# A change to a kernel

A Trainium2 kernel in Tile. Each change is traced through the code before it is run; then its result is given, and at the end why.

## The inputs

From the reference program:

~~~python
kernel_name = 'mk_cond_resid_d2_seqx_r2_b4e9fa'
~~~

The reference program's inputs, by name, type and shape:

~~~text
x: float32 [8, 512, 512]
cond_256: float32 [8, 128]
mask_SxS_bk1: bool [512, 512]
L0_cond_Wq: float32 [512, 512]
L0_cond_Wk: float32 [512, 512]
L0_cond_Wv: float32 [512, 512]
L0_cond_Wo: float32 [512, 512]
L0_cond_rms_scale: float32 [512]
L0_cond_Wc: float32 [1024, 128]
L0_cond_bc: float32 [1024]
L1_cond_q_right: float32 [4, 128]
L1_cond_spectral_gate: float32 [1, 1, 1, 128]
~~~

## The kernel

This version passes the check below.

~~~python
from contextlib import ExitStack
import concourse.bass as bass
import concourse.tile as tile
from concourse import mybir
from concourse._compat import with_exitstack
F32 = mybir.dt.float32
FR = mybir.dt.float32r
I32 = mybir.dt.int32
U8 = mybir.dt.uint8
AF = mybir.ActivationFunctionType
ALU = mybir.AluOpType
AX = mybir.AxisListType
PSUM = bass.MemoryType.PSUM
DRAM = bass.MemoryType.DRAM
B, S, E, P = 8, 512, 512, 128
H, D = 16, 32
NC = E // P
KL = 128
K0 = S - KL
SCALE = D ** -0.5
NEG = -1.0e30
def f32(ap):
    return ap.bitcast(F32)
def small_constants(nc, new, sb, ps, params, wb, mod, nm):
    cond, rms, wc, bc, qr, gate = params
    condT = sb.tile([P, B], F32, name="condT")
    nc.sync.dma_start(condT, cond)
    wcT = new("qh", "wcT", F32, (P, 2 * E))
    nc.sync.dma_start(wcT, wc)
    bcT = sb.tile([P, 8], F32, name="bcT")
    nc.sync.dma_start(bcT, bc)
    rmsT = sb.tile([P, NC], F32, name="rmsT")
    nc.sync.dma_start(rmsT, rms)
    qrT = sb.tile([P, 4], F32, name="qrT")
    nc.sync.dma_start(qrT, qr)
    gateT = sb.tile([P, 1], F32, name="gateT")
    nc.sync.dma_start(gateT, gate)
    sl = sb.tile([P, B], F32, name="sl")
    nc.scalar.activation(sl, condT, AF.Exp, scale=-1.0)
    nc.vector.tensor_scalar_add(sl, sl, 1.0)
    nc.vector.reciprocal(sl, sl)
    nc.vector.tensor_mul(sl, sl, condT)
    pm = ps.tile([P, 8, B], F32, name="pm", tag="pp")
    for j in range(8):
        nc.tensor.matmul(pm[:, j, :], wcT[:, j * P:(j + 1) * P], sl, start=True, stop=True)
    nc.vector.tensor_tensor(mod, pm, bcT.unsqueeze(2).to_broadcast([P, 8, B]), ALU.add)
    nc.vector.tensor_scalar(wb, mod[:, 4:8, :], -1.0, -1.0, ALU.mult, ALU.add)
    nc.vector.tensor_tensor(wb, wb, rmsT.unsqueeze(2).to_broadcast([P, NC, B]), ALU.mult)
    sq = sb.tile([P, B], F32, name="sqq")
    nn = sb.tile([P, 2], F32, name="nn")
    nc.vector.tensor_mul(sq, condT, condT)
    nc.vector.tensor_reduce(nn[:, 0:1], sq, AX.X, ALU.add)
    sq2 = sb.tile([P, 4], F32, name="sq2")
    nc.vector.tensor_mul(sq2, qrT, qrT)
    nc.vector.tensor_reduce(nn[:, 1:2], sq2, AX.X, ALU.add)
    nc.vector.tensor_scalar_add(nn, nn, 1.0e-8)
    rn = sb.tile([P, 2], F32, name="rn")
    tn = sb.tile([P, 2], F32, name="tn")
    nc.scalar.activation(rn, nn, AF.Ln)
    nc.scalar.activation(rn, rn, AF.Exp, scale=-0.5)
    for _ in range(2):
        nc.vector.tensor_mul(tn, rn, rn)
        nc.vector.tensor_mul(tn, tn, nn)
        nc.vector.tensor_scalar(tn, tn, -0.5, 1.5, ALU.mult, ALU.add)
        nc.vector.tensor_mul(rn, rn, tn)
    ql = sb.tile([P, 2, 4], F32, name="ql4")
    qq = sb.tile([P, 2, 4], F32, name="qr4")
    nc.vector.tensor_scalar(ql[:, 0, :], condT[:, 0:4], rn[:, 0:1], None, ALU.mult)
    nc.vector.tensor_scalar(ql[:, 1, :], ql[:, 0, :], -1.0, None, ALU.mult)
    nc.vector.tensor_scalar(qq[:, 0, :], qrT, rn[:, 1:2], None, ALU.mult)
    nc.vector.tensor_scalar(qq[:, 0, :], qq[:, 0, :], gateT, None, ALU.mult)
    nc.vector.tensor_scalar(qq[:, 1, :], qq[:, 0, :], -1.0, None, ALU.mult)
    left = [[(0, 0), (1, 1), (2, 1), (3, 1)], [(1, 0), (0, 0), (3, 1), (2, 0)],
            [(2, 0), (3, 0), (0, 0), (1, 1)], [(3, 0), (2, 1), (1, 0), (0, 0)]]
    right = [[(0, 0), (1, 0), (2, 0), (3, 0)], [(1, 1), (0, 0), (3, 1), (2, 0)],
             [(2, 1), (3, 0), (0, 0), (1, 1)], [(3, 1), (2, 1), (1, 0), (0, 0)]]
    lm = sb.tile([P, 4, 4], F32, name="lm")
    rm = sb.tile([P, 4, 4], F32, name="rm")
    for i in range(4):
        for j in range(4):
            c, s = left[i][j]
            nc.vector.tensor_copy(lm[:, i, j:j + 1], ql[:, s, c:c + 1])
            c, s = right[i][j]
            nc.vector.tensor_copy(rm[:, i, j:j + 1], qq[:, s, c:c + 1])
    tm = sb.tile([P, 4, 4], F32, name="tm")
    for k in range(4):
        dst = nm if k == 0 else tm
        nc.vector.tensor_tensor(dst, lm[:, :, k:k + 1].to_broadcast([P, 4, 4]),
                                rm[:, k:k + 1, :].to_broadcast([P, 4, 4]), ALU.mult)
        if k:
            nc.vector.tensor_add(nm, nm, tm)
    for i in range(4):
        nc.vector.tensor_scalar_add(nm[:, i, i:i + 1], nm[:, i, i:i + 1], 1.0)
@with_exitstack
def tile_kernel(ctx, tc, xT, xk, cond, mask, wq, wk, wv, wo, rms, wc, bc, qr, gate, cst, hot, yT):
    nc = tc.nc
    nc.scalar.preload_act_table_set("natural_log_exp_and_others")
    cs = ctx.enter_context(tc.tile_pool(name="cs", bufs=1))
    fi = cs.tile([1, 1], I32, name="fi")
    consts = cs.tile([P, 2 * P + 1], F32, name="consts")
    nc.sync.dma_start(consts, cst)
    ident, iota = consts[:, 0:P], consts[:, P:2 * P + 1]
    ones = cs.tile([P, P], F32, name="ones")
    nc.vector.memset(ones, 1.0)
    eps = cs.tile([P, 1], F32, name="eps")
    nc.vector.memset(eps, 1.0e-6)
    wb = cs.tile([P, NC, B], F32, name="wb")
    mod = cs.tile([P, 8, B], F32, name="mod")
    nm = cs.tile([P, 4, 4], F32, name="nm")
    shared = (ident, ones, eps, wb, mod, nm)
    params = (cond, rms, wc, bc, qr, gate)
    narrow_path(tc, xT, xk, mask, wq, wk, wv, wo, iota, hot, params, yT, shared, fi)
    wide = nc.values_load(fi[0:1, 0:1], min_val=0, max_val=1 << 26)
    with tc.If(wide > 0):
        wide_path(tc, xT, mask, wq, wk, wv, wo, yT, shared)
def read_mask(nc, new, sb, ps, mask, iota, ident, ones, fi, sel, deadb):
    m0 = new("mt", "m0", U8)
    mc = sb.tile([P, 1], U8, name="mc")
    nc.sync.dma_start(m0[:, K0:S], mask[0:1, K0:S].to_broadcast([P, KL]))
    nc.sync.dma_start(mc, mask[0:1, K0:S].rearrange("o t -> t o"))
    m0f = new("nw2", "m0f")
    nc.vector.tensor_copy(deadb, m0[:, K0:S])
    livec = sb.tile([P, 1], F32, name="livec")
    nc.vector.tensor_copy(livec, mc)
    fl = sb.tile([P, 4], F32, name="fl")
    nc.vector.tensor_reduce(fl[:, 2:3], deadb, AX.X, ALU.min)
    nc.vector.tensor_scalar(deadb, deadb, fl[:, 2:3], None, ALU.subtract)
    nc.vector.tensor_scalar(livec, livec, fl[:, 2:3], -1.0, ALU.subtract, ALU.mult)
    nc.vector.tensor_scalar(livec, livec, 1.0, None, ALU.add)
    lv = new("nw", "lv", F32, (P, KL))
    nc.vector.tensor_scalar(lv, deadb, -1.0, 1.0, ALU.mult, ALU.add)
    nc.vector.tensor_mul(lv, lv, iota[:, 0:P])
    nc.vector.tensor_reduce(fl[:, 3:4], lv, AX.X, ALU.max)
    oh = sb.tile([P, 1], F32, name="oh")
    nc.vector.tensor_mul(oh, livec, iota[:, P:P + 1])
    nc.vector.tensor_tensor(oh, oh, fl[:, 3:4], ALU.is_equal)
    nc.vector.tensor_scalar(sel, ident, livec, None, ALU.mult)
    nc.vector.scalar_tensor_tensor(sel, deadb, oh, sel, ALU.mult, ALU.add)
    def flag():
        mk = new("nw2", "mk", U8, (P, NC, S))
        nc.sync.dma_start(mk, mask.rearrange("(c p) t -> p c t", p=P))
        nc.sync.dma_start(m0[:, 0:K0], mask[0:1, 0:K0].to_broadcast([P, K0]))
        nc.vector.tensor_copy(m0f[:, 0:K0], m0[:, 0:K0])
        nc.vector.tensor_reduce(fl[:, 1:2], m0f[:, 0:K0], AX.X, ALU.add)
        nc.vector.tensor_scalar(fl[:, 2:3], fl[:, 2:3], float(K0), None, ALU.add)
        nc.vector.tensor_tensor(fl[:, 2:3], fl[:, 2:3], fl[:, 1:2], ALU.subtract)
        for c in range(NC):
            df = new("nw", f"df{c}")
            nc.vector.tensor_tensor(df, mk[:, c, :], m0, ALU.not_equal)
            nc.vector.tensor_reduce(fl[:, 0:1], df, AX.X, ALU.add)
            nc.vector.tensor_add(fl[:, 2:3], fl[:, 2:3], fl[:, 0:1])
        pf = ps.tile([1, 1], F32, name="pf", tag="pp")
        nc.tensor.matmul(pf, fl[:, 2:3], ones[:, 0:1], start=True, stop=True)
        nc.vector.tensor_copy(fi, pf)
    return flag
def finish_rstd(nc, ps, ssq, v, r, ones, eps, eng):
    pss = ps.tile([P, S], F32, name="pss", tag="pp")
    nc.tensor.matmul(pss, ones, ssq, start=True, stop=True)
    nc.scalar.activation(v, pss, AF.Identity, bias=eps, scale=1.0 / E)
    nc.scalar.activation(r, v, AF.Ln)
    nc.scalar.activation(r, r, AF.Exp, scale=-0.5)
    eng.tensor_tensor(v, v, r, ALU.mult)
    eng.tensor_tensor(v, v, r, ALU.mult)
    eng.tensor_scalar(v, v, -0.5, 1.5, ALU.mult, ALU.add)
    eng.tensor_tensor(r, r, v, ALU.mult)
def finish_x1(nc, o, r, x, b, c, wb, mod):
    nc.vector.tensor_tensor(o, o, r, ALU.mult)
    nc.scalar.activation(o, o, AF.Identity, bias=mod[:, c, b:b + 1], scale=wb[:, c, b:b + 1])
    nc.gpsimd.tensor_tensor(o, o, x, ALU.add)
def finish_y(nc, y, x1, b, i, nm, yT):
    nc.scalar.activation(y, x1[0], AF.Copy, scale=nm[:, i, 0:1])
    for j in range(1, NC):
        nc.vector.scalar_tensor_tensor(y, x1[j], nm[:, i, j:j + 1], y, ALU.mult, ALU.add)
    nc.sync.dma_start(yT[b, :, i, :], y)
def narrow_path(tc, xT, xk, mask, wq, wk, wv, wo, iota, hot, params, yT, shared, fi):
    nc = tc.nc
    ident, ones, eps, wb, mod, nm = shared
    with ExitStack() as ctx:
        keep = ctx.enter_context(tc.tile_pool(name="keep", bufs=1))
        sb = ctx.enter_context(tc.tile_pool(name="sb", bufs=1))
        dr = ctx.enter_context(tc.tile_pool(name="dr", bufs=1, space=DRAM))
        ps = ctx.enter_context(tc.tile_pool(name="ps", bufs=2, space=PSUM))
        BUFS = {"raw": 2, "a": 12, "wq": 16, "qh": 2, "ql": 1, "xh": 6, "xl": 6, "o": 8, "p": 6, "y": 2,
                "nw": 2, "nw2": 2, "v": 2, "xres": 1, "mt": 1, "mx": 2, "ss": 1, "rstd": 1}
        def new(tag, name, dt=F32, shape=(P, S)):
            return sb.tile(list(shape), dt, name=name, tag=tag, bufs=BUFS[tag])
        qst = [keep.tile([P, 4, 2, S], FR, name=f"qst{i}") for i in range(2)]
        kst = [keep.tile([P, 4, 2, KL], FR, name=f"kst{i}") for i in range(2)]
        kbd = [keep.tile([P, 2, 4, KL], FR, name=f"kbd{i}") for i in range(2)]
        sel = keep.tile([P, P], F32, name="sel")
        deadb = keep.tile([P, KL], F32, name="deadb")
        kd = [dr.tile([B, 2, P, 2, KL], F32, name=f"kd{i}") for i in range(2)]
        vd = dr.tile([B, P, E], F32, name="vd")
        split = {}
        flag = read_mask(nc, new, keep, ps, mask, iota, ident, ones, fi, sel, deadb)
        def load_split(key, w, tag, engs):
            split[key] = ([], [])
            for c in range(NC):
                if c % 2 == 0:
                    raw = new("raw", f"raw_{key}{c}", F32, (P, 2, E))
                    nc.sync.dma_start(raw, w[:, c:c + 2, :])
                h = new(tag, f"{key}h{c}", FR)
                l = new(tag, f"{key}l{c}", FR)
                nc.scalar.copy(h, raw[:, c % 2, :])
                engs[c % len(engs)].tensor_tensor(l, raw[:, c % 2, :], f32(h), ALU.subtract)
                split[key][0].append(h)
                split[key][1].append(l)
        GB = 4
        xr = {}
        xks = {}
        def load_xk(g):
            for i in range(GB):
                xr[g, i] = new("o", f"xr{g}{i}")
                nc.sync.dma_start(xr[g, i], xk[g * GB + i])
        def gather(g):
            for e in range(NC):
                h = new("xh", f"xkh{g}{e}", FR, (P, GB, KL))
                l = new("xl", f"xkl{g}{e}", FR, (P, GB, KL))
                pg = ps.tile([P, GB, KL], F32, name=f"pg{g}{e}", tag="pp")
                for i in range(GB):
                    nc.tensor.matmul(pg[:, i, :], xr[g, i][:, e * P:(e + 1) * P], sel, start=True, stop=True)
                nc.scalar.copy(h, pg)
                nc.vector.tensor_tensor(l, pg, f32(h), ALU.subtract)
                xks[g, e] = (h, l)
        def passes(key, x, e):
            (h, l), (xh, xl) = (split[key][0][e], split[key][1][e]), x
            return (h, xh), (l, xh), (h, xl)
        def key_chunk(g, c):
            if True:
                pk = ps.tile([P, GB, KL], F32, name=f"pk{g}{c}", tag="pm" if c % 2 else "ps")
                for e in range(NC):
                    for n, (w, x) in enumerate(passes("k", xks[g, e], e)):
                        nc.tensor.matmul(pk, w[:, c * P:(c + 1) * P], x,
                                         start=(e == 0 and n == 0), stop=(e == NC - 1 and n == 2))
                kh = new("p", f"kh{g}{c}", FR, (P, GB, KL))
                kl = new("p", f"kl{g}{c}", FR, (P, GB, KL))
                nc.scalar.copy(kh, pk)
                nc.vector.tensor_tensor(kl, pk, f32(kh), ALU.subtract)
                for n, t in enumerate((kh, kl)):
                    nc.sync.dma_start(kd[n][g * GB:(g + 1) * GB, c // 2, :, c % 2, :].rearrange("b p t -> p b t"), f32(t))
        def value_part(g, i):
            if True:
                pv = ps.tile([P, E], F32, name=f"pv{g}{i}", tag="pp")
                for e in range(NC):
                    for n, (w, x) in enumerate(passes("v", xks[g, e], e)):
                        nc.tensor.matmul(pv, x[:, i, :], w,
                                         start=(e == 0 and n == 0), stop=(e == NC - 1 and n == 2))
                vs = new("y", f"vs{g}{i}")
                nc.scalar.copy(vs, pv)
                nc.sync.dma_start(vd[g * GB + i], vs)
        load_xk(0)
        load_split("k", wk, "a", [nc.gpsimd, nc.vector])
        gather(0)
        for c in range(NC):
            key_chunk(0, c)
        load_split("v", wv, "wq", [nc.gpsimd, nc.vector])
        for i in range(GB):
            value_part(0, i)
        load_xk(1)
        hotf = new("qh", "hotf", F32, (8, 8 * KL))
        hotr = new("qh", "hotr", FR, (8, 8 * KL))
        biasr = new("rstd", "biasr", FR, (1, KL))
        nc.sync.dma_start(hotf, hot)
        nc.scalar.copy(hotr, hotf)
        nc.scalar.activation(biasr, deadb[0:1, :], AF.Copy, scale=NEG)
        for i in range(2):
            nc.gpsimd.memset(f32(kbd[i]), 0.0)
            nc.sync.dma_start(f32(qst[i][104:105]).rearrange("p h c (k t) -> p (h c k) t", t=P),
                              ones[0:1, :].unsqueeze(1).to_broadcast([1, 8 * NC, P]))
            nc.sync.dma_start(f32(kst[i][96:104]).rearrange("p h c k -> p (h c k)"), f32(hotr))
            nc.sync.dma_start(f32(kst[i][104:105]).rearrange("p h c k -> p (h c) k"),
                              f32(biasr).unsqueeze(1).to_broadcast([1, 8, KL]))
        gather(1)
        load_split("q", wq, "wq", [nc.gpsimd, nc.vector])
        NS = B * NC
        x_split, q_pair, q_max, p_of, v_of, a_of, o_of, ssum, x_res, rs = {}, {}, {}, {}, {}, {}, {}, {}, {}, {}
        po_of = {}
        def split_x(b, e0):
            raw = new("raw", f"xraw{b}_{e0}", F32, (P, 2, S))
            nc.sync.dma_start(raw, xT[b, :, e0:e0 + 2, :])
            for e in (e0, e0 + 1):
                early = b == 0 and e0
                h = new("a" if early else "xh", f"xh{b}_{e}", FR)
                l = new("a" if early else "xl", f"xl{b}_{e}", FR)
                nc.scalar.copy(h, raw[:, e - e0, :])
                nc.gpsimd.tensor_tensor(l, raw[:, e - e0, :], f32(h), ALU.subtract)
                x_split[b, e] = (h, l)
        def load_keys(p):
            b, i = p // 2, p % 2
            for n, src in enumerate((0, 0, 1)):
                nc.sync.dma_start(f32(kst[i][32 * n:32 * n + 32]).rearrange("d h c t -> d h (c t)"),
                                  kd[src][b, i].rearrange("(h d) c t -> d h (c t)", d=D))
        def load_diagonals(p):
            b, i = p // 2, p % 2
            for h in range(4):
                nc.sync.dma_start(f32(kbd[i][32 * h:32 * h + 32, :, h, :]), kd[0][b, i, 32 * h:32 * h + 32])
        def load_values(b):
            v_of[b] = new("v", f"v{b}")
            nc.sync.dma_start(v_of[b], vd[b])
        def q_ops(g):
            b, c = divmod(g, NC)
            p, cc = divmod(g, 2)
            if cc == 0:
                q_pair[p] = (new("qh", f"qh{p}", FR, (P, 2, S)), new("ql", f"ql{p}", FR, (P, 2, S)))
            pq = ps.tile([P, S], F32, name=f"pq{g}", tag="pp")
            def mm(e, n):
                w, x = passes("q", x_split[b, e], e)[n]
                nc.tensor.matmul(pq, w[:, c * P:(c + 1) * P], x,
                                 start=(e == 0 and n == 0), stop=(e == NC - 1 and n == 2))
            def end():
                qh, ql = q_pair[p]
                nc.scalar.copy(qh[:, cc, :], pq)
                nc.vector.tensor_tensor(ql[:, cc, :], pq, f32(qh[:, cc, :]), ALU.subtract)
            return [lambda e=e, n=n: mm(e, n) for e in range(NC) for n in range(3)] + [end]
        def stack_q(p):
            qh, ql = q_pair[p]
            for n, t in enumerate((qh, ql, qh)):
                for h in range(4):
                    nc.sync.dma_start(f32(qst[p % 2][32 * n:32 * n + 32, h, :, :]), f32(t[32 * h:32 * h + 32, :, :]))
        def max_ops(g):
            p, cc = divmod(g, 2)
            if cc == 0:
                q_max[p] = new("mx", f"mx{p}", F32, (P, NC, 4, 2))
            mx = q_max[p]
            def one(sc):
                pm = ps.tile([P, 4, KL], F32, name=f"pm{g}_{sc}", tag="pm")
                nc.tensor.matmul(pm, q_pair[p][0][:, cc, sc * P:(sc + 1) * P], kbd[p % 2][:, cc, :, :],
                                 start=True, stop=True)
                nc.vector.tensor_reduce(mx[:, sc, :, cc], pm, AX.X, ALU.max)
            return [lambda sc=sc: one(sc) for sc in range(NC)]
        def stack_max(p):
            mx = q_max[p]
            pt = ps.tile([8, S], F32, name=f"pt{p}", tag="pm")
            for sc in range(NC):
                nc.tensor.transpose(pt[:, sc * P:(sc + 1) * P], mx[:, sc].rearrange("p h c -> p (h c)"), ident)
            mt = new("mt", f"mt{p}", FR, (8, S))
            nc.scalar.copy(mt, pt)
            nc.sync.dma_start(f32(qst[p % 2][96:104]).rearrange("p h c s -> p (h c) s"),
                              f32(mt).unsqueeze(1).to_broadcast([8, 8, S]))
        def st_ops(g):
            p, cc = divmod(g, 2)
            p_of[g] = []
            def one(h):
                pst = ps.tile([P, S], F32, name=f"pst{g}_{h}", tag="ps")
                nc.tensor.matmul(pst, kst[p % 2][0:105, h, cc, :], qst[p % 2][0:105, h, cc, :],
                                 start=True, stop=True)
                pr = new("p", f"p{g}_{h}")
                nc.scalar.activation(pr, pst, AF.Exp, scale=SCALE)
                p_of[g].append(pr)
            return [lambda h=h: one(h) for h in range(4)]
        def av(g):
            b, c = divmod(g, NC)
            pav = ps.tile([P, S], F32, name=f"pav{g}", tag="pav", bufs=1)
            psm = ps.tile([P, S], F32, name=f"psm{g}", tag="psm", bufs=1)
            for h in (3, 2, 1, 0):
                nc.tensor.matmul(psm[32 * h:32 * h + 32, :], ones[:, 0:32], p_of[g][h], start=True, stop=True,
                                 tile_position=(0, 32 * h))
            for h in (3, 2, 1, 0):
                nc.tensor.matmul(pav[32 * h:32 * h + 32, :], v_of[b][:, c * P + 32 * h:c * P + 32 * h + 32],
                                 p_of[g][h], start=True, stop=True, tile_position=(0, 32 * h))
            r = new("nw", f"r{g}")
            t = new("nw2", f"t{g}")
            nc.scalar.activation(r, psm, AF.Ln)
            nc.scalar.activation(r, r, AF.Exp, scale=-1.0)
            nc.vector.tensor_tensor(t, psm, r, ALU.mult)
            nc.vector.scalar_tensor_tensor(r, t, 2.0, r, ALU.subtract, ALU.mult)
            nc.vector.tensor_tensor(t, pav, r, ALU.mult)
            ah = new("a", f"ah{g}", FR)
            al = new("a", f"al{g}", FR)
            nc.gpsimd.tensor_scalar(ah, t, 1.0, 0.0, ALU.mult, ALU.add)
            nc.gpsimd.tensor_tensor(al, t, f32(ah), ALU.subtract)
            a_of[g] = (ah, al)
        def wo_mm(b, oc, e, n):
            if (b, oc) not in po_of:
                tag = "pp" if b < B - 1 or oc > 1 else "pm"
                po_of[b, oc] = ps.tile([P, S], F32, name=f"po{b}_{oc}", tag=tag)
            w, a = passes("o", a_of[b * NC + e], e)[n]
            nc.tensor.matmul(po_of[b, oc], w[:, oc * P:(oc + 1) * P], a,
                             start=(e == 0 and n == 0), stop=(e == NC - 1 and n == 2))
        def wo_end(b, oc):
            po = po_of[b, oc]
            o = o_of[b, oc] = new("o", f"o{b}_{oc}")
            nc.scalar.copy(o, po)
            if oc == 0:
                ssum[b] = new("ss", f"ss{b}")
                nc.scalar.activation(ssum[b], po, AF.Square)
            else:
                q = new("nw", f"sq{b}_{oc}")
                nc.scalar.activation(q, po, AF.Square)
                nc.gpsimd.tensor_tensor(ssum[b], ssum[b], q, ALU.add)
        def wo_ops(b, oc):
            return ([lambda e=e, n=n: wo_mm(b, oc, e, n) for e in range(NC) for n in range(3)]
                    + [lambda: wo_end(b, oc)])
        def rstd_of(b):
            rs[b] = new("rstd", f"rstd{b}")
            finish_rstd(nc, ps, ssum[b], new("nw", f"v{b}"), rs[b], ones, eps,
                        nc.gpsimd if b < B - 1 else nc.vector)
        def load_res(b, c):
            t = new("xres", f"xres{b}_{c}", F32, (P, 2, S))
            nc.sync.dma_start(t, xT[b, :, c:c + 2, :])
            x_res[b, c], x_res[b, c + 1] = t[:, 0, :], t[:, 1, :]
        def x1(b, c):
            finish_x1(nc, o_of[b, c], rs[b], x_res[b, c], b, c, wb, mod)
        def y_out(b, i):
            finish_y(nc, new("y", f"y{b}_{i}"), [o_of[b, c] for c in range(NC)], b, i, nm, yT)
        def spread(streams):
            at = []
            for k, (ops, lo, hi) in enumerate(streams):
                for n, op in enumerate(ops):
                    at.append((lo + (hi - lo) * (n + 0.5) / len(ops), k, n, op))
            for _, _, _, op in sorted(at, key=lambda t: t[:3]):
                op()
        def at_batch(g, lag):
            b, i = divmod(g - lag, NC)
            return (b, i) if 0 <= b < B else (None, i)
        split_x(0, 0)
        split_x(0, 2)
        for g in range(-4, NS + 12):
            st = []
            pr, odd = divmod(g, 2)
            if g < 0:
                st.append(([lambda: key_chunk(1, g + 4)], 0.0, 0.3))
                st.append(([lambda: value_part(1, g + 4)], 0.3, 1.0))
            if g == -1:
                st.append(([flag, lambda: small_constants(nc, new, keep, ps, params, wb, mod, nm)], 0.9, 1.0))
            if g == 0:
                st.append(([lambda: load_split("o", wo, "wq", [nc.gpsimd, nc.vector])], 0.0, 0.2))
            if 0 <= g - 1 < NS:
                st.append(([lambda: av(g - 1)], 0.0, 0.1))
            if not odd and 0 <= pr + 2 < NS // 2:
                st.append(([lambda: load_diagonals(pr + 2)], 0.0, 0.05))
            if not odd and 0 <= pr + 1 < NS // 2:
                st.append(([lambda: load_keys(pr + 1)], 0.0, 0.05))
            if odd and 0 <= pr + 1 < NS // 2:
                st.append(([lambda: stack_max(pr + 1)], 0.0, 0.1))
            if 0 <= g + 4 < NS:
                st.append((q_ops(g + 4), 0.05, 0.6))
            b, i = at_batch(g, -5)
            if b is not None and i == 0 and b > 0:
                st.append(([lambda e=e: split_x(b, e) for e in (0, 2)], 0.0, 0.7))
            b2, i = at_batch(g, -1)
            if b2 is not None and i == 0:
                st.append(([lambda: load_values(b2)], 0.5, 0.6))
            if odd and 0 <= pr + 2 < NS // 2:
                st.append(([lambda: stack_q(pr + 2)], 1.0, 1.0))
            if 0 <= g < NS:
                st.append((st_ops(g), 0.05, 0.95))
            if 0 <= g + 3 < NS:
                st.append((max_ops(g + 3), 0.1, 1.0))
            b3, i3 = at_batch(g, 5)
            if b3 is not None:
                st.append((wo_ops(b3, i3), 0.4, 1.0))
            b4, i4 = at_batch(g, 9)
            if b4 is not None:
                ops = {0: [lambda: load_res(b4, 0), lambda: rstd_of(b4), lambda: x1(b4, 0), lambda: x1(b4, 1),
                           lambda: load_res(b4, 2)],
                       1: [lambda: x1(b4, 2), lambda: x1(b4, 3), lambda: y_out(b4, 0)],
                       2: [lambda: y_out(b4, 1), lambda: y_out(b4, 2)],
                       3: [lambda: y_out(b4, 3)]}[i4]
                st.append((ops, 0.0, 0.9))
            spread(st)
def wide_path(tc, xT, mask, wq, wk, wv, wo, yT, shared):
    nc = tc.nc
    ident, ones, eps, wb, mod, nm = shared
    with ExitStack() as ctx:
        sb = ctx.enter_context(tc.tile_pool(name="wsb", bufs=1))
        ps = ctx.enter_context(tc.tile_pool(name="wps", bufs=2, space=PSUM))
        w = {}
        for key, src in (("q", wq), ("k", wk), ("v", wv), ("o", wo)):
            w[key] = sb.tile([P, NC, E], F32, name=f"w_{key}")
            nc.sync.dma_start(w[key], src)
        mk = sb.tile([P, NC, S], U8, name="wmk")
        nc.sync.dma_start(mk, mask.rearrange("(c p) t -> p c t", p=P))
        mb = sb.tile([P, NC, S], F32, name="wmb")
        nc.vector.tensor_copy(mb, mk)
        nc.vector.tensor_scalar(mb, mb, NEG, None, ALU.mult)
        for b in range(B):
            x = sb.tile([P, NC, S], F32, name=f"wx{b}", tag="wx")
            nc.sync.dma_start(x, xT[b])
            qk = {}
            for key in ("q", "k"):
                t = qk[key] = sb.tile([P, NC, S], F32, name=f"w{key}T{b}", tag=f"w{key}T")
                for c in range(NC):
                    pp = ps.tile([P, S], F32, name=f"wp{key}{b}{c}", tag="pp")
                    for e in range(NC):
                        nc.tensor.matmul(pp, w[key][:, e, c * P:(c + 1) * P], x[:, e, :],
                                         start=(e == 0), stop=(e == NC - 1))
                    nc.scalar.copy(t[:, c, :], pp)
            v = sb.tile([P, NC, E], F32, name=f"wv{b}", tag="wvv")
            for c in range(NC):
                pp = ps.tile([P, E], F32, name=f"wpv{b}{c}", tag="pp")
                for e in range(NC):
                    nc.tensor.matmul(pp, x[:, e, c * P:(c + 1) * P], w["v"][:, e, :],
                                     start=(e == 0), stop=(e == NC - 1))
                nc.scalar.copy(v[:, c, :], pp)
            a = sb.tile([P, NC, S], F32, name=f"wa{b}", tag="wa")
            for h in range(H):
                c, r0 = h // 4, 32 * (h % 4)
                pt = sb.tile([P, NC, S], F32, name=f"wpt{b}{h}", tag="wpt", bufs=2)
                for sc in range(NC):
                    pss = ps.tile([P, S], F32, name=f"wps{b}{h}{sc}", tag="pm")
                    nc.tensor.matmul(pss, qk["q"][r0:r0 + 32, c, sc * P:(sc + 1) * P], qk["k"][r0:r0 + 32, c, :],
                                     start=True, stop=True, tile_position=(r0, 0))
                    s = sb.tile([P, S], F32, name=f"ws{b}{h}{sc}", tag="ws", bufs=2)
                    nc.vector.scalar_tensor_tensor(s, pss, SCALE, mb[:, sc, :], ALU.mult, ALU.add)
                    st = sb.tile([P, 3], F32, name=f"wst{b}{h}{sc}", tag="wst", bufs=2)
                    nc.vector.tensor_reduce(st[:, 0:1], s, AX.X, ALU.max)
                    nc.vector.tensor_scalar(st[:, 1:2], st[:, 0:1], 0.1 * NEG, -1.0, ALU.max, ALU.mult)
                    nc.scalar.activation(s, s, AF.Exp, bias=st[:, 1:2])
                    nc.vector.tensor_reduce(st[:, 2:3], s, AX.X, ALU.add)
                    nc.vector.reciprocal(st[:, 2:3], st[:, 2:3])
                    nc.vector.tensor_scalar(s, s, st[:, 2:3], -1.0, ALU.mult, ALU.mult)
                    ptr = ps.tile([P, NC, P], F32, name=f"wptr{b}{h}{sc}", tag="ps")
                    for kc in range(NC):
                        nc.tensor.transpose(ptr[:, kc, :], s[:, kc * P:(kc + 1) * P], ident)
                    nc.scalar.copy(pt[:, :, sc * P:(sc + 1) * P], ptr)
                pav = ps.tile([32, S], F32, name=f"wpav{b}{h}", tag="pav", bufs=1)
                for kc in range(NC):
                    nc.tensor.matmul(pav, v[:, kc, 32 * h:32 * h + 32], pt[:, kc, :],
                                     start=(kc == 0), stop=(kc == NC - 1))
                ah = sb.tile([32, S], F32, name=f"wah{b}{h}", tag="wah", bufs=2)
                nc.scalar.copy(ah, pav)
                nc.sync.dma_start(a[r0:r0 + 32, c, :], ah)
            ss = sb.tile([P, S], F32, name=f"wss{b}", tag="wss")
            os = []
            for oc in range(NC):
                pp = ps.tile([P, S], F32, name=f"wpo{b}{oc}", tag="pp")
                for e in range(NC):
                    nc.tensor.matmul(pp, w["o"][:, e, oc * P:(oc + 1) * P], a[:, e, :],
                                     start=(e == 0), stop=(e == NC - 1))
                o = sb.tile([P, S], F32, name=f"wo{b}{oc}", tag="wo", bufs=4)
                nc.scalar.copy(o, pp)
                os.append(o)
                if oc == 0:
                    nc.scalar.activation(ss, o, AF.Square)
                else:
                    q = sb.tile([P, S], F32, name=f"wsq{b}{oc}", tag="wsq")
                    nc.scalar.activation(q, o, AF.Square)
                    nc.vector.tensor_add(ss, ss, q)
            v = sb.tile([P, S], F32, name=f"wms{b}", tag="wsq")
            r = sb.tile([P, S], F32, name=f"wr{b}", tag="wr")
            finish_rstd(nc, ps, ss, v, r, ones, eps, nc.vector)
            for c in range(NC):
                finish_x1(nc, os[c], r, x[:, c, :], b, c, wb, mod)
            for i in range(NC):
                finish_y(nc, sb.tile([P, S], F32, name=f"wy{b}{i}", tag="wy", bufs=2), os, b, i, nm, yT)
def kernel(x, cond_256, mask_SxS_bk1, L0_cond_Wq, L0_cond_Wk, L0_cond_Wv, L0_cond_Wo, L0_cond_rms_scale,
           L0_cond_Wc, L0_cond_bc, L1_cond_q_right, L1_cond_spectral_gate):
    import numpy as np
    import concourse.bacc as bacc
    from concourse.bass_utils import run_bass_kernel_spmd
    def lay(w):
        return np.asarray(w).T.reshape(NC, P, E).transpose(1, 0, 2)
    x = np.asarray(x)
    cst = np.zeros((P, 2 * P + 1), np.float32)
    cst[:, 0:P] = np.eye(P)
    cst[:, P:2 * P] = np.arange(1, P + 1)
    cst[:, 2 * P] = np.arange(1, P + 1)
    hot = np.zeros((8, 8, KL), np.float32)
    hot[np.arange(8), np.arange(8)] = -1.0
    host = {
        "xT": x.transpose(0, 2, 1).reshape(B, NC, P, S).transpose(0, 2, 1, 3),
        "xk": x[:, K0:, :],
        "cond": np.asarray(cond_256).T,
        "mask": np.asarray(mask_SxS_bk1),
        "wq": lay(L0_cond_Wq),
        "wk": lay(L0_cond_Wk),
        "wv": lay(L0_cond_Wv),
        "wo": lay(L0_cond_Wo),
        "rms": np.asarray(L0_cond_rms_scale).reshape(NC, P).T,
        "wc": np.asarray(L0_cond_Wc).T,
        "bc": np.asarray(L0_cond_bc).reshape(8, P).T,
        "qr": np.asarray(L1_cond_q_right).T,
        "gate": np.asarray(L1_cond_spectral_gate).reshape(1, P).T,
        "cst": cst,
        "hot": hot.reshape(8, 8 * KL),
    }
    nc = bacc.Bacc("TRN2", target_bir_lowering=False, num_devices=1)
    arrays, args = {}, []
    for name, a in host.items():
        a = np.ascontiguousarray(a)
        arrays[f"in_{name}"] = a
        args.append(nc.dram_tensor(f"in_{name}", a.shape, mybir.dt.from_np(a.dtype), kind="ExternalInput").ap())
    args.append(nc.dram_tensor("out_y", (B, P, NC, S), F32, kind="ExternalOutput").ap())
    with tile.TileContext(nc, schedule_with_timeline_sim=True) as tc:
        tile_kernel(tc, *args)
    r = run_bass_kernel_spmd(nc, [arrays], core_ids=[0])
    y = np.asarray(r.results[0]["out_y"])
    return y.transpose(0, 3, 2, 1).reshape(B, S, E)
~~~

## The check

Each version is built for the chip and then run in the instruction-level simulator with its race detector on. The run must end, and the outputs must be finite and agree with the reference within bounds. A version can fail by a data race, a semaphore race, a deadlock, NaN or inf, wrong values, a read of memory that it has not written, or a refusal by the build. The simulator fills memory that was never written with NaN and refuses most reads of bytes that still belong to an earlier tile. Tile gives a tile its slot at its first write; tiles of one tag take their slots in the order in which the code first writes them, while other ready work may be reordered; a deadlock over slots is found when the kernel is built.

## Change 1, to the kernel above

~~~diff
--- before.py
+++ after.py
@@ -192,6 +192,7 @@
         kd = [dr.tile([B, 2, P, 2, KL], F32, name=f"kd{i}") for i in range(2)]
         vd = dr.tile([B, P, E], F32, name="vd")
         split = {}
+        ctx.enter_context(tc.manual_schedule(engines={mybir.EngineType.PE}))
         flag = read_mask(nc, new, keep, ps, mask, iota, ident, ones, fi, sel, deadb)
         def load_split(key, w, tag, engs):
             split[key] = ([], [])
@@ -210,12 +211,17 @@
         xks = {}
         def load_xk(g):
             for i in range(GB):
-                xr[g, i] = new("o", f"xr{g}{i}")
+                if g == 0:
+                    xr[g, i] = new("o", f"xr{g}{i}")
+                else:
+                    if i % 2 == 0:
+                        t = new("qh", f"xr{g}{i}", F32, (P, 2, E))
+                    xr[g, i] = t[:, i % 2, :]
                 nc.sync.dma_start(xr[g, i], xk[g * GB + i])
         def gather(g):
             for e in range(NC):
-                h = new("xh", f"xkh{g}{e}", FR, (P, GB, KL))
-                l = new("xl", f"xkl{g}{e}", FR, (P, GB, KL))
+                h = new("o" if g else "xh", f"xkh{g}{e}", FR, (P, GB, KL))
+                l = new("o" if g else "xl", f"xkl{g}{e}", FR, (P, GB, KL))
                 pg = ps.tile([P, GB, KL], F32, name=f"pg{g}{e}", tag="pp")
                 for i in range(GB):
                     nc.tensor.matmul(pg[:, i, :], xr[g, i][:, e * P:(e + 1) * P], sel, start=True, stop=True)
@@ -251,27 +257,10 @@
         load_xk(0)
         load_split("k", wk, "a", [nc.gpsimd, nc.vector])
         gather(0)
+        load_xk(1)
+        load_split("q", wq, "wq", [nc.gpsimd, nc.vector])
         for c in range(NC):
             key_chunk(0, c)
-        load_split("v", wv, "wq", [nc.gpsimd, nc.vector])
-        for i in range(GB):
-            value_part(0, i)
-        load_xk(1)
-        hotf = new("qh", "hotf", F32, (8, 8 * KL))
-        hotr = new("qh", "hotr", FR, (8, 8 * KL))
-        biasr = new("rstd", "biasr", FR, (1, KL))
-        nc.sync.dma_start(hotf, hot)
-        nc.scalar.copy(hotr, hotf)
-        nc.scalar.activation(biasr, deadb[0:1, :], AF.Copy, scale=NEG)
-        for i in range(2):
-            nc.gpsimd.memset(f32(kbd[i]), 0.0)
-            nc.sync.dma_start(f32(qst[i][104:105]).rearrange("p h c (k t) -> p (h c k) t", t=P),
-                              ones[0:1, :].unsqueeze(1).to_broadcast([1, 8 * NC, P]))
-            nc.sync.dma_start(f32(kst[i][96:104]).rearrange("p h c k -> p (h c k)"), f32(hotr))
-            nc.sync.dma_start(f32(kst[i][104:105]).rearrange("p h c k -> p (h c) k"),
-                              f32(biasr).unsqueeze(1).to_broadcast([1, 8, KL]))
-        gather(1)
-        load_split("q", wq, "wq", [nc.gpsimd, nc.vector])
         NS = B * NC
         x_split, q_pair, q_max, p_of, v_of, a_of, o_of, ssum, x_res, rs = {}, {}, {}, {}, {}, {}, {}, {}, {}, {}
         po_of = {}
@@ -413,52 +402,110 @@
         def at_batch(g, lag):
             b, i = divmod(g - lag, NC)
             return (b, i) if 0 <= b < B else (None, i)
-        split_x(0, 0)
-        split_x(0, 2)
-        for g in range(-4, NS + 12):
+        def last_rows():
+            hotf = new("ql", "hotf", F32, (8, 8 * KL))
+            hotr = new("xres", "hotr", FR, (8, 8 * KL))
+            biasr = new("rstd", "biasr", FR, (1, KL))
+            nc.sync.dma_start(hotf, hot)
+            nc.scalar.copy(hotr, hotf)
+            nc.scalar.activation(biasr, deadb[0:1, :], AF.Copy, scale=NEG)
+            for i in range(2):
+                nc.gpsimd.memset(f32(kbd[i]), 0.0)
+                nc.sync.dma_start(f32(qst[i][104:105]).rearrange("p h c (k t) -> p (h c k) t", t=P),
+                                  ones[0:1, :].unsqueeze(1).to_broadcast([1, 8 * NC, P]))
+                nc.sync.dma_start(f32(kst[i][96:104]).rearrange("p h c k -> p (h c k)"), f32(hotr))
+                nc.sync.dma_start(f32(kst[i][104:105]).rearrange("p h c k -> p (h c) k"),
+                                  f32(biasr).unsqueeze(1).to_broadcast([1, 8, KL]))
+        def last_batch():
+            b = B - 1
+            xs = []
+            for c in (0, 2):
+                load_res(b, c)
+            for oc in range(NC):
+                for n in range(3):
+                    wo_mm(b, oc, NC - 1, n)
+            pss = ps.tile([P, S], F32, name=f"pss{b}", tag="ps")
+            for oc in range(NC):
+                po = po_of[b, oc]
+                q = new("nw" if oc % 2 else "nw2", f"sq{b}_{oc}")
+                nc.scalar.activation(q, po, AF.Square)
+                nc.tensor.matmul(pss, ones, q, start=(oc == 0), stop=(oc == NC - 1))
+                o_of[b, oc] = new("xh", f"o{b}_{oc}")
+                nc.vector.tensor_copy(o_of[b, oc], po)
+            v, r = new("nw", f"v{b}"), new("rstd", f"rstd{b}")
+            nc.scalar.activation(v, pss, AF.Identity, bias=eps, scale=1.0 / E)
+            nc.scalar.activation(r, v, AF.Ln)
+            nc.scalar.activation(r, r, AF.Exp, scale=-0.5)
+            nc.vector.tensor_tensor(v, v, r, ALU.mult)
+            nc.vector.scalar_tensor_tensor(v, v, -0.5, r, ALU.mult, ALU.mult)
+            nc.vector.scalar_tensor_tensor(r, v, 1.5, r, ALU.add, ALU.mult)
+            rs[b] = r
+            for c in range(NC):
+                x1(b, c)
+            for i in range(NC):
+                y_out(b, i)
+        for g in range(-3, NS + 1):
             st = []
             pr, odd = divmod(g, 2)
-            if g < 0:
-                st.append(([lambda: key_chunk(1, g + 4)], 0.0, 0.3))
-                st.append(([lambda: value_part(1, g + 4)], 0.3, 1.0))
-            if g == -1:
-                st.append(([flag, lambda: small_constants(nc, new, keep, ps, params, wb, mod, nm)], 0.9, 1.0))
+            if g == -3:
+                split_x(0, 0)
+                split_x(0, 2)
+                load_split("v", wv, "wq", [nc.gpsimd, nc.vector])
+                last_rows()
+            if -3 <= g < 0:
+                st.append(([lambda i=i: value_part(0, i) for i in ((0, 1), (2,), (3,))[g + 3]], 0.2, 0.8))
+                st.append(([(lambda: gather(1)) if g == -3 else (lambda: None)]
+                           + [lambda c=c: key_chunk(1, c) for c in ((0,), (1,), (2, 3))[g + 3]], 0.2, 1.0))
+            if 0 <= g < 4:
+                st.append(([lambda: value_part(1, g)], 0.4, 1.0))
             if g == 0:
+                st.append(([lambda: small_constants(nc, new, keep, ps, params, wb, mod, nm)], 0.9, 1.0))
+            if g == -2:
+                st.append(([flag], 0.9, 1.0))
+            if g == 4:
                 st.append(([lambda: load_split("o", wo, "wq", [nc.gpsimd, nc.vector])], 0.0, 0.2))
             if 0 <= g - 1 < NS:
                 st.append(([lambda: av(g - 1)], 0.0, 0.1))
-            if not odd and 0 <= pr + 2 < NS // 2:
+            if odd and 0 <= pr + 2 < NS // 2:
                 st.append(([lambda: load_diagonals(pr + 2)], 0.0, 0.05))
             if not odd and 0 <= pr + 1 < NS // 2:
                 st.append(([lambda: load_keys(pr + 1)], 0.0, 0.05))
+                st.append(([lambda: stack_q(pr + 1)], 1.0, 1.0))
             if odd and 0 <= pr + 1 < NS // 2:
-                st.append(([lambda: stack_max(pr + 1)], 0.0, 0.1))
-            if 0 <= g + 4 < NS:
-                st.append((q_ops(g + 4), 0.05, 0.6))
-            b, i = at_batch(g, -5)
-            if b is not None and i == 0 and b > 0:
+                st.append(([lambda: stack_max(pr + 1)], 1.1, 1.1))
+            if 0 <= g + 3 < NS:
+                st.append((q_ops(g + 3), 0.05, 0.6))
+            b, i = divmod(g + 4, NC)
+            if 0 < b < B and i == 0:
                 st.append(([lambda e=e: split_x(b, e) for e in (0, 2)], 0.0, 0.7))
-            b2, i = at_batch(g, -1)
-            if b2 is not None and i == 0:
-                st.append(([lambda: load_values(b2)], 0.5, 0.6))
-            if odd and 0 <= pr + 2 < NS // 2:
-                st.append(([lambda: stack_q(pr + 2)], 1.0, 1.0))
+            bv, i = divmod(g + 1, NC)
+            if bv < B and g >= -1 and i == 0:
+                st.append(([lambda: load_values(bv)], 0.5, 0.6))
             if 0 <= g < NS:
-                st.append((st_ops(g), 0.05, 0.95))
-            if 0 <= g + 3 < NS:
-                st.append((max_ops(g + 3), 0.1, 1.0))
-            b3, i3 = at_batch(g, 5)
-            if b3 is not None:
-                st.append((wo_ops(b3, i3), 0.4, 1.0))
-            b4, i4 = at_batch(g, 9)
-            if b4 is not None:
-                ops = {0: [lambda: load_res(b4, 0), lambda: rstd_of(b4), lambda: x1(b4, 0), lambda: x1(b4, 1),
-                           lambda: load_res(b4, 2)],
-                       1: [lambda: x1(b4, 2), lambda: x1(b4, 3), lambda: y_out(b4, 0)],
-                       2: [lambda: y_out(b4, 1), lambda: y_out(b4, 2)],
-                       3: [lambda: y_out(b4, 3)]}[i4]
-                st.append((ops, 0.0, 0.9))
+                st.append((st_ops(g), 0.15, 0.95))
+            if 0 <= g + 2 < NS:
+                st.append((max_ops(g + 2), 0.1, 1.0))
+            bw, i = divmod(g - 5, NC)
+            if bw >= 0 and g < 29:
+                st.append((wo_ops(bw, i), 0.4, 1.0))
+            if g in (29, 30):
+                for oc in ((0, 1), (2, 3))[g - 29]:
+                    st.append((wo_ops(B - 2, oc), 0.1, 0.9))
+            if g in (31, 32):
+                st.append(([lambda oc=oc, e=e, n=n: wo_mm(B - 1, oc, e, n) for e in range(g - 29)
+                            for oc in ((0, 1), (2, 3))[g - 31] for n in range(3)], 0.2, 1.0))
+                if g == 32:
+                    st.append(([lambda oc=oc, n=n: wo_mm(B - 1, oc, 2, n) for oc in (0, 1) for n in range(3)], 0.2, 1.0))
+            bf, i = divmod(g - 9, NC)
+            fin = [lambda b: load_res(b, 0), rstd_of, lambda b: x1(b, 0), lambda b: x1(b, 1), lambda b: load_res(b, 2),
+                   lambda b: x1(b, 2), lambda b: x1(b, 3), lambda b: y_out(b, 0), lambda b: y_out(b, 1),
+                   lambda b: y_out(b, 2), lambda b: y_out(b, 3)]
+            if bf >= 0 and g < 29:
+                st.append(([lambda f=f: f(bf) for f in (fin[0:5], fin[5:8], fin[8:10], fin[10:])[i]], 0.0, 0.9))
+            if 29 <= g < 33:
+                st.append(([lambda f=f: f(B - 3 + (g - 29) // 2) for f in (fin[0:7], fin[7:])[(g - 29) % 2]], 0.0, 0.9))
             spread(st)
+        last_batch()
 def wide_path(tc, xT, mask, wq, wk, wv, wo, yT, shared):
     nc = tc.nc
     ident, ones, eps, wb, mod, nm = shared
~~~

### Trace

**1. The hunks, in order.**
- `tc.manual_schedule(engines={mybir.EngineType.PE})` is entered over the narrow path.
- `load_xk(1)` now uses two "qh" tiles of (P, 2, E). `gather(1)` puts its h and l tiles in "o".
- Of the key chunks and value parts, the prologue keeps only the group 0 key chunks. The "q" weights load before "v", and `hotf`/`hotr` move to "ql"/"xres" inside `last_rows`.
- The main loop is `range(-3, NS + 1)`. Lags change: `q_ops(g + 3)`, `max_ops(g + 2)`, `stack_q(pr + 1)`, `load_diagonals` on odd g.
- The tail is compressed: `wo_ops(B - 2, oc)` runs in pairs at g = 29 and 30, batch 7 is opened at 31 and 32, and `last_batch` finishes it.
- `wo_mm`, `finish_rstd`, `BUFS` and the PSUM tags are unchanged.

**2. What the new first line means.** Its implementation is not printed. By its name and argument, TensorE instructions keep the order in which the code traces them, while the other engines may still be reordered. The Trainium skill's page on TensorE says matmuls start and complete in program order, so a matmul waiting on something holds back every later matmul. PSUM slots therefore need care. The pool has `bufs=2` for "pp", "pm" and "ps", plus one each for "pav" and "psm", which is 8 banks and the whole PSUM.

**3. Do the moved SBUF tiles find slots?**
- "qh" has 2 slots, taken by the two `xr` tiles. At g = -3, `gather(1)` is the first of two ops in 0.2..1.0, at 0.4. `qh0` is first written in `end()` of `q_ops(0)`, at 0.05 + 0.55·12.5/13 = 0.579. The readers precede the new writer.
- "o" has 8 slots. The four `xr[0,i]` end with `gather(0)`, then `gather(1)` takes eight, last read by `value_part(1, 3)` at g = 3. The first `o_of` comes at g = 5.
- "wq" has 16 slots: q 8 and v 8. The o weights at g = 4 follow the last v read at g = 3.
- "xh" has 6 slots: 4 from `gather(0)` and 2 from `split_x(0, 0)`. `split_x(0, 2)` goes to "a", which is 8 k tiles + 4 = 12.
- `wcT` takes `qh0`'s slot at g = 0, after `max_ops(1)` at g = -1. `qh2` comes at g = 1.

These close on the order of the calls.

**4. Are the moved reads written first?** `load_diagonals(0)` runs at g = -3, where pr = -2. Its source `kd[0][0, 0]` was written by `key_chunk(0, 0)` and `key_chunk(0, 1)`, and the memset of `kbd` in `last_rows` is traced earlier in that trip. `load_keys(0)` and `stack_q(0)` run at g = -2, with `q_ops(0)` and `q_ops(1)` at -3 and -2. `stack_max(0)` at g = -1 follows `max_ops(0)` and `max_ops(1)`. `load_values(0)` at g = -1 reads `vd[0]`, written at g = -3. `st_ops(0)` at g = 0 follows all of these.

**5. How many "pp" tiles are open in the early trips?** At g = -3, `pq0` is open from 0.071 to 0.579. `value_part(0, 0)` at 0.35 and `gather(1)` at 0.4 are whole units, so the second slot cycles for them; `value_part(0, 1)` at 0.65 follows. At g = -2, `value_part(0, 2)` is at 0.5, while `flag`'s `pf` at 0.95 comes after `pq1` has ended. At g = 0, `value_part(1, 0)` is at 0.7 and `small_constants` at 0.95, both after `pq3`. Never more than two are open at once.

**6. A middle trip, g = 9.** `pq12` opens at 0.071. The finish stream has five ops in 0..0.9, so `rstd_of(0)` is at 0.27. Its `pss` is "pp" and takes the second slot, which an activation on ScalarE frees. `wo_ops(1, 0)` opens `po` at 0.423 and waits only for that activation. Two open, and each wait points backwards in PE order.

**7. The "a" ring under fixed PE order.** Batch b holds 8 tiles until `wo_ops(b, 3)` at g = 4b+8, and `av(4b+4)` and `av(4b+5)` make 12. `ah` of 4b+6 waits on GpSimd. Could that stop PE? Its `t` holds one "nw2" slot and `av(4b+7)` takes the other, so `psm` and `pav` are still released. `wo_ops(b, 3)` is then reached and frees e = 0. No cycle here.

**8. The tail at g = 29.** Is a third "pp" tile wanted while two are open? The lines are:

`for oc in ((0, 1), (2, 3))[g - 29]: st.append((wo_ops(B - 2, oc), 0.1, 0.9))`

`tag = "pp" if b < B - 1 or oc > 1 else "pm"`

With b = 6 both accumulators are "pp". Each stream has 13 ops, so both first matmuls fall at 0.1 + 0.8·0.5/13 = 0.131 and both second ones at 0.1923. `po6_0` and `po6_1` now own both slots. Their last matmuls are at 0.1 + 0.8·11.5/13 = 0.808 and their `wo_end` at 0.869.

The finish stream at g = 29 is `(fin[0:7], fin[7:])[0]` with b = 5: seven ops in 0..0.9. `rstd_of(5)` is the second, at 0.9·1.5/7 = 0.1929, and it calls `finish_rstd`:

`pss = ps.tile([P, S], F32, name="pss", tag="pp")`
`nc.tensor.matmul(pss, ones, ssq, start=True, stop=True)`

So the PE order is two matmuls of each `po6` accumulator, then `pss`, then the remaining ten of each. The `pss` matmul needs a "pp" slot. That comes only once `po6_0` or `po6_1` has been read by `wo_end`, which needs its later matmuls, and those stand behind `pss` on PE. This is a cycle.

**9. Can another order break it?** `pss` is the third first write of the tag, and "pp" has `bufs=2`, so neither a spare bank nor another tag is available. With free PE ordering the later `po6` matmuls could pass `pss`; the new `manual_schedule` removes that freedom.

**10. The rest of the tail.** At g = 30 the finish stream is `fin[7:]`, with no PSUM. At g = 31 `rstd_of(6)` uses "pp" while batch 7's oc 0 and 1 use "pm", and `max_ops` ended at g = 29, so that trip has room. At g = 32 oc 2 and 3 take "pp" without a `pss`, and `last_batch` puts its `pss` in "ps". Only g = 29 collides.

**11. Weighing.** The cycle in step 8 follows from the fixed order and two slots, and does not depend on timing. It would be met while the kernel is being built, before any value exists. The remaining doubt is the unseen meaning of `manual_schedule`: if it let PE work pass a blocked matmul, the version could pass. The forecast is a deadlock over the "pp" slots at g = 29.

Verdict before the run: it deadlocks (chance of passing: 10 in 100).

### Result

The version deadlocked.

~~~text
DeadlockException: Deadlock detected!
Tile xres5_2_4008 (needed by I-4009, InstDMACopy from kernel.py::389) is waiting for a slot of tag 'xres' of pool 'sb' (bufs=1); all of that tag's slots are held by xres5_0_3957.
Tile pss_3967 (needed by I-3968, InstMatmult from kernel.py::158) is waiting for a slot of tag 'pp' of pool 'ps' (bufs=2); all of that tag's slots are held by po6_0_3959, po6_1_3961.
If the tiles on a line above must be live at the same time, raise bufs= for their tag or give some of them another tag.
  line 632, in kernel: with tile.TileContext(nc, schedule_with_timeline_sim=True) as tc:
~~~

## Trying a fix

Step 8 found this fault: `pss_3967`, needed by `I-3968`, waits for tag 'pp' while `po6_0_3959` and `po6_1_3961` hold both slots, and their remaining matmuls stand behind it on PE. The repair must trace `pss` before both accumulators open.

~~~diff
--- before.py
+++ after.py
@@ -491,5 +491,5 @@
             if g in (29, 30):
                 for oc in ((0, 1), (2, 3))[g - 29]:
-                    st.append((wo_ops(B - 2, oc), 0.1, 0.9))
+                    st.append((wo_ops(B - 2, oc), 0.3, 0.9))
             if g in (31, 32):
                 st.append(([lambda oc=oc, e=e, n=n: wo_mm(B - 1, oc, e, n) for e in range(g - 29)
~~~

The first `po6` matmuls move to 0.3 + 0.6·0.5/13 = 0.323, after `pss` at 0.193. The second accumulator then waits only for the ScalarE read of `pss`, and both `wo_end` calls stay inside the trip at 0.877. Batch 6 still closes at g = 30, before its "a" tiles are needed at g = 31. The residual risk is the tail behind the old stop: one "xres" slot in `last_batch`, and values no run has yet checked. Chance of passing: 78 in 100.

The patched version passed the check.

The run confirms that placing `pss` before both `po6` tiles removes the deadlock and that the tail passes the check; it was not run on a chip. The patch cures the fault, yet it also moves the first matmuls of batch 6 later in the traced order at g = 30, which has no `pss`. The cause's "must trace `pss` before both accumulators open" is too strong: opening before the second, or taking tag "ps" in `finish_rstd`, is another possible mend.

## Why change 1 failed

Two rules meet here. A tile waits until a slot of its tag is released, as the message shows. The order of TensorE work is taken as code order under `tc.manual_schedule(engines={mybir.EngineType.PE})`, a reading of an unprinted call that the runs fit. The earlier passing kernel ran one `wo_ops` stream at g = 29 and had no q work left, so the rstd found a slot; its PE order was not fixed either. The "xres" wait was likely a consequence, since `x1(5, 0)` and `x1(5, 1)` need the rstd; its lines are unchanged in the patched version, which passes.

On a chip. The build stops while the instructions are being ordered, so no program exists and nothing reaches a chip.

The trace in hindsight. The forecast was right. Step 8 decided it, and its positions and its two-then-ten split recount correctly. Step 9 is false in "neither a spare bank nor another tag is available": no bank is spare, but `last_batch` already puts its own `pss` in the existing "ps" tag, whose score tiles are each emptied by an `Exp`. The patched version needs no other tag, only another order. The trace left out the "xres" line of the message. Steps 2, 9 and 11 rested on a guess at `manual_schedule`; the results fit it, though whether free PE ordering would escape was not run. The first result does not test the early trips of steps 3 to 7 directly; the patched version keeps those lines and passes, which also agrees with step 10 that g = 29 alone collided.

To carry over. When TensorE order is fixed, sort the ops of each trip whose streams differ by position and count the open accumulators of each PSUM tag at every new first write, including tiles allocated inside helpers such as `finish_rstd`. If all slots of the tag are open there, at least one of them must be freed by work that does not stand behind the new write.
